# A change to a kernel

A Trainium2 kernel in raw Bass. Each change is traced through the code before it is run; then its result is given, and at the end why.

## The inputs

From the reference program:

~~~python
kernel_name = 'mk_adaln_attn_ffn_d1_seqx_r8_3b5f33'
~~~

The reference program's inputs, by name, type and shape:

~~~text
x: float32 [32, 128, 128]
cond_512: float32 [32, 64]
L0_cond_weight: float32 [128, 128]
L0_cond_bias: float32 [128]
L0_cond_affine_w: float32 [128, 64]
L0_cond_affine_b: float32 [128]
L0_attn_Wq: float32 [128, 1024]
L0_attn_Wk: float32 [128, 256]
L0_attn_Wv: float32 [128, 256]
L0_attn_Wpost: float32 [1024, 128]
L0_cond2_k_aff_w: float32 [128, 64]
L0_cond2_k_aff_b: float32 [128]
L0_cond2_k_w: float32 [128, 128]
L0_cond2_k_b: float32 [128]
L0_cond2_o_aff_w: float32 [128, 64]
L0_cond2_o_aff_b: float32 [128]
L0_cond2_o_w: float32 [128, 128]
L0_cond2_o_b: float32 [128]
L0_ffn_gate_w: float32 [8, 128]
L0_ffn_W1: float32 [8, 128, 128]
L0_ffn_b1: float32 [8, 128]
L0_ffn_W2: float32 [8, 128, 128]
L0_ffn_b2: float32 [8, 128]
~~~

## The kernel

This version passes the check below. Parts that the changes do not touch are left out, as marked.

~~~python
from contextlib import ExitStack
import numpy as np
import concourse.bass as bass
from concourse import mybir
F32 = mybir.dt.float32
BF16 = mybir.dt.bfloat16
I32 = mybir.dt.int32
ALU = mybir.AluOpType
ACT = mybir.ActivationFunctionType
AX = mybir.AxisListType
P = 128
BATCH = 32
TOKENS = BATCH * P
COND = 64
GROUPS, HPG, KEY = 4, 4, 64
HEADS = GROUPS * HPG
PAIRS = GROUPS // 2
# ... lines 18 to 20 left out
EXPERTS = 8
CAP = int(1.25 * TOKENS / EXPERTS)
QUAD = 4
# ... lines 24 to 28 left out
EARLY, RECENT = range(BATCH - QUAD), range(BATCH - QUAD, BATCH)
LOOP_FROM, LOOP_TO = 4, BATCH - 2
def build(nc, xT, condT, aff_wT, aff_b, mod_wT, mod_b, wq, wk, wv, wpost, gate_wT,
          w1, b1T, w2, b2, out):
    ctx = ExitStack()
    with ctx:
        def sb(name, shape, dt=F32):
            return ctx.enter_context(nc.sbuf_tensor(name, shape, dt))
        def pb(name, shape, dt=F32):
            return ctx.enter_context(nc.psum_tensor(name, shape, dt))
        def sem(name):
            return ctx.enter_context(nc.semaphore(name))
        x_all = sb("x_all", [P, TOKENS])
        tok_all = sb("tok_all", [P, TOKENS])
        acc_all = sb("acc_all", [P, BATCH, P])
# ... lines 44 to 51 stand in the diff
        cond_sb = sb("cond_sb", [COND, BATCH])
        affw_sb = sb("affw_sb", [COND, 3, P])
        affb_sb = sb("affb_sb", [P, 3])
        modw_sb = sb("modw_sb", [P, 3, P])
        modb_sb = sb("modb_sb", [P, 3])
        wq_sb = sb("wq_sb", [P, HEADS * KEY])
        wk_sb = sb("wk_sb", [P, GROUPS * KEY])
        wv_sb = sb("wv_sb", [P, GROUPS * KEY])
# ... lines 60 to 65 left out
        style = sb("style", [P, 3, BATCH])
        demod = sb("demod", [P, 3, BATCH])
# ... lines 68 to 72 left out
        newton = sb("newton", [P, 3, BATCH])
        xs = sb("xs", [P, 2, P])
        y_raw = sb("y_raw", [P, P])
        yT = sb("yT", [P, P])
        qT = sb("qT", [P, 2, PAIRS, HPG, P])
        q16 = sb("q16", [P, 2, PAIRS, HPG, P], BF16)
# ... lines 79 to 86 stand in the diff
        attT = sb("attT", [P, CHUNKS, P])
        x1s = sb("x1s", [P, P])
        kxT = sb("kxT", [P, P])
        kx2 = sb("kx2", [P, 2, 2 * P])
        pair = sb("pair", [P, SHIFTS, P])
        score = sb("score", [P, MH, 2 * MH])
# ... lines 93 to 100 left out
        mix = sb("mix", [P, P])
        mixT = sb("mixT", [P, P])
# ... lines 103 to 126 left out
        bank_s = pb("bank_s", [P, HPG, P])
        bank_t = [pb(f"bank_t{i}", [P, HPG, P]) for i in range(2)]
        bank_a = [pb(f"bank_a{i}", [P, 512]) for i in range(2)]
        misc = [pb(f"misc{i}", [P, QUAD, P]) for i in range(3)]
# ... lines 131 to 135 left out
        s_ld_mod, s_ld_modw, s_ld_x0, s_ld_x, s_ld_qkv = (sem("ld_mod"), sem("ld_modw"), sem("ld_x0"),
                                                         sem("ld_x"), sem("ld_qkv"))
        s_ld_post, s_ld_ffn = sem("ld_post"), sem("ld_ffn")
        s_out = sem("out_written")
        s_const, s_blank, s_zero, s_warm = sem("const"), sem("blank"), sem("zero"), sem("warm")
        s_style_mm, s_style, s_sq, s_power_mm = sem("style_mm"), sem("style"), sem("sq"), sem("power_mm")
        s_power, s_root, s_demod = sem("power"), sem("root"), sem("demod")
        s_xs, s_y_mm, s_y_raw, s_yT, s_xy = sem("xs"), sem("y_mm"), sem("y_raw"), sem("yT"), sem("xy")
        s_q_mm, s_q, s_kv_mm, s_k, s_v = sem("q_mm"), sem("q"), sem("kv_mm"), sem("k"), sem("v")
        s_q16, s_k16 = sem("q16"), sem("k16")
# ... lines 146 to 152 stand in the diff
        s_pair, s_score, s_twice, s_mirror = sem("pair"), sem("score"), sem("twice"), sem("mirror")
        s_hmax, s_shifted, s_weight = sem("hmax"), sem("shifted"), sem("weight")
        s_hden, s_hrden, s_lo, s_hi = sem("hden"), sem("hrden"), sem("lo"), sem("hi")
        s_msum, s_mix, s_mixT_mm, s_mixT = sem("msum"), sem("mix"), sem("mixT_mm"), sem("mixT")
        s_o_mm, s_tok, s_log_mm, s_log = sem("o_mm"), sem("tok"), sem("log_mm"), sem("log")
        s_rt, s_rt_exp, s_cnt_mm, s_gT_mm, s_gT = sem("rt"), sem("rt_exp"), sem("cnt_mm"), sem("gT_mm"), sem("gT")
        s_b2_mm, s_b2 = sem("b2_mm"), sem("b2")
        s_gate_now, s_w2_now, s_b1 = sem("gate_now"), sem("w2_now"), sem("b1")
        s_w1, s_h_mm, s_h, s_e_mm = sem("w1"), sem("h_mm"), sem("h"), sem("e_mm")
        s_e = sem("e")
        ROUTE_STEPS = {}
        def n(b):
            return b + 1
        def need(eng, s, v):
            if not (isinstance(v, int) and v <= 0):
# ... lines 168 to 188 stand in the diff
            with eng.Fori(LOOP_FROM // 2, LOOP_TO // 2) as two:
                slot(two * 2, 0)
                slot(two * 2 + 1, 1)
            for s in range(LOOP_TO, BATCH + 3):
                slot(s, s % 2)
        def s_is(s, number):
            return isinstance(s, int) and s == number
        def late(s):
# ... lines 197 to 204 stand in the diff
            V = nc.vector
# ... lines 206 to 216 stand in the diff
            dve.wait_ge(s_ld_modw, 16)
            V.tensor_tensor(modw_sq[:, :, :], modw_sb[:, :, :], modw_sb[:, :, :], ALU.mult).then_inc(s_sq, 1)
            dve.wait_ge(s_style, 3)
            V.tensor_tensor(style_sq[:, :, :], style[:, :, :], style[:, :, :], ALU.mult).then_inc(s_sq, 1)
            dve.wait_ge(s_power_mm, 1)
            V.tensor_scalar(power[:, :, :], misc[1][:, 0, 0:3 * BATCH].rearrange("p (m b) -> p m b", m=3),
                            EPS, None, ALU.add).then_inc(s_power, 1)
            dve.wait_ge(s_root, 1)
            V.reciprocal(inv_root[:, :, :], root[:, :, :]).then_inc(s_demod, 1)
            dve.wait_ge(s_demod, 1)
            V.tensor_tensor(newton[:, :, :], inv_root[:, :, :], inv_root[:, :, :], ALU.mult).then_inc(s_demod, 1)
            dve.wait_ge(s_demod, 2)
            V.tensor_tensor(newton[:, :, :], newton[:, :, :], power[:, :, :], ALU.mult).then_inc(s_demod, 1)
            dve.wait_ge(s_demod, 3)
            V.tensor_scalar(newton[:, :, :], newton[:, :, :], -0.5, 1.5, ALU.mult, ALU.add).then_inc(s_demod, 1)
            dve.wait_ge(s_demod, 4)
            V.tensor_tensor(demod[:, :, :], newton[:, :, :], inv_root[:, :, :], ALU.mult).then_inc(s_demod, 1)
            dve.wait_ge(s_zero, 4)
            dve.wait_ge(s_owned, 3)
# ... lines 236 to 243 stand in the diff
                V.reciprocal(recip_den[:, g % 2, :].unsqueeze(2), att_bank(g)[:, :, KEY:KEY + 1]).then_inc(s_rden, 1)
            def normalise(s, g):
                need(dve, s_attT_mm, 2 * n(s - 1))
                dve.wait_ge(s_rden, 4 * s + g + 1)
                V.tensor_tensor(att[:, HPG * g:HPG * (g + 1), :], att_bank(g)[:, :, 0:KEY],
                                recip_den[:, g % 2, :].unsqueeze(2).to_broadcast([P, HPG, KEY]),
                                ALU.mult).then_inc(s_att, 1)
# ... lines 251 to 271 left out
            def second_choice(tiles, exps):
# ... lines 273 to 275 left out
                step(V.scalar_tensor_tensor(out=rs, in0=fi, scalar=-2.0, in1=gt, op0=ALU.mult, op1=ALU.add))
                step(V.tensor_reduce(top, rs, AX.X, ALU.max))
                step(V.tensor_tensor(cd, rs, over_e(top), ALU.is_equal))
                step(V.tensor_tensor(cd, cd, over_t(rank8, tiles), ALU.mult))
                step(V.tensor_reduce(key_, cd, AX.X, ALU.max))
                step(V.tensor_tensor(ch, over_t(rank8, tiles), over_e(key_), ALU.is_equal))
                step(V.tensor_tensor(ch, ch, fi, ALU.add))
            def slot(s, j):
# ... lines 284 to 294 stand in the diff
                    V.tensor_tensor(mix_lo[:, :, :].rearrange("p r (h e) -> p r h e", e=MD),
                                    weight[:, jd, 0:MH // 2, :].unsqueeze(3).to_broadcast([P, MH // 2, MH, MD]),
                                    bass.AP(kx2, jd * 2 * P, [[4 * P, P], [MD, MH // 2], [MD, MH], [1, MD]]),
                                    ALU.mult).then_inc(s_lo, 1)
                if D:
                    V.tensor_reduce(h_den[:, :], weight[:, jd, :, :].rearrange("p r h -> p h r"), AX.X,
                                    ALU.add).then_inc(s_hden, 1)
                    dve.wait_ge(s_lo, 4 * d + 1)
                    V.tensor_tensor(mix_lo[:, 0:4, :], mix_lo[:, 0:4, :], mix_lo[:, 4:8, :], ALU.add).then_inc(s_lo, 1)
                if C:
                    dve.wait_ge(s_post_mm, n(c))
                    dve.wait_ge(s_xy, n(c))
                    V.tensor_tensor(x_all[:, col(c)], misc[2][:, 0, :], x_all[:, col(c)], ALU.add).then_inc(s_x1T, 1)
                if D:
# ... lines 309 to 311 left out
                    V.tensor_tensor(mix_lo[:, 0:2, :], mix_lo[:, 0:2, :], mix_lo[:, 2:4, :], ALU.add).then_inc(s_lo, 1)
                    dve.wait_ge(s_lo, 4 * d + 3)
                    V.tensor_tensor(mix_lo[:, 0, :], mix_lo[:, 0, :], mix_lo[:, 1, :], ALU.add).then_inc(s_lo, 1)
                def mixed():
                    if D:
                        dve.wait_ge(s_lo, 4 * d + 4)
                        dve.wait_ge(s_hi, 4 * d + 4)
                        V.tensor_tensor(mix_sum[:, :], mix_lo[:, 0, :], mix_hi[:, 0, :], ALU.add).then_inc(s_msum, 1)
# ... lines 320 to 322 left out
                        V.tensor_tensor(mix[:, :].rearrange("p (h e) -> p h e", e=MD),
                                        mix_sum[:, :].rearrange("p (h e) -> p h e", e=MD),
                                        h_rden[:, :].unsqueeze(2).to_broadcast([P, MH, MD]), ALU.mult).then_inc(s_mix, 1)
                def head_scores():
                    if H:
                        dve.wait_ge(s_pair, n(h))
                        need(dve, s_shifted, n(h - 1))
                        V.tensor_reduce(score[:, 0:SHIFTS, 0:MH], pair[:, :, :].rearrange("p r (h e) -> p r h e", e=MD),
                                        AX.X, ALU.add).then_inc(s_score, 1)
# ... lines 332 to 335 left out
                    if H:
                        dve.wait_ge(s_twice, n(h))
                        top = MH // 2 - 1
                        V.tensor_reduce(score[:, SHIFTS:MH, 0:MH],
                                        bass.AP(score, top * (2 * MH - 1) + MH,
                                                [[2 * MH * MH, P], [-(2 * MH - 1), top], [1, MH], [1, 1]]),
                                        AX.X, ALU.max).then_inc(s_mirror, 1)
# ... lines 343 to 352 left out
                if late(s):
                    head_scores()
                    mixed()
                    if s == BATCH + 2:
                        second_choice(EARLY, 1)
                else:
                    mixed()
                    head_scores()
                if s_is(s, BATCH + 1):
# ... lines 362 to 398 stand in the diff
            second_choice(RECENT, 2)
            ROUTE_STEPS["count"] = step(V.tensor_reduce(count[:, :], chosen[:, :, :].rearrange("p t e -> p e t"),
                                                        AX.X, ALU.add))
            step(V.tensor_reduce(r_key[:, :], gates[:, :, :], AX.X, ALU.add))
            step(V.reciprocal(r_max[:, :], r_key[:, :]))
            step(V.tensor_tensor(gates[:, :, :], gates[:, :, :], over_e(r_max[:, :]), ALU.mult))
            step(V.tensor_tensor(gates[:, :, :], gates[:, :, :], chosen[:, :, :], ALU.mult))
            dve.wait_ge(s_cnt_mm, 1)
            step(V.tensor_scalar(keep[:, :], misc[0][:, 0, 0:EXPERTS], float(CAP), None, ALU.is_le))
# ... lines 408 to 425 left out
            for q in range(QUADS):
                dve.wait_ge(s_b2_mm, q + 1)
                t = acc_all[:, q * QUAD:(q + 1) * QUAD, :]
                V.tensor_tensor(t, t, bank_b[q % len(bank_b)], ALU.add).then_inc(s_b2, 1)
            dve.wait_ge(s_b2, QUADS)
            with dve.Fori(0, runs) as k:
                with dve.Fori(0, QUADS // 2) as two:
                    q = two * 2
                    for i in range(2):
                        dve.wait_ge(s_gate_now, k + 1)
                        dve.wait_ge(s_e_mm, k * QUADS + q + i + 1)
                        for t in range(QUAD):
# ... lines 438 to 440 left out
                            V.scalar_tensor_tensor(out=row, in0=bank_e[i][:, t, :], scalar=gate, in1=row,
                                                   op0=ALU.mult, op1=ALU.add).then_inc(s_e, 1)
        @block.sync
        def _(sp):
# ... lines 445 to 447 left out
            sp.dma_start(modw_sb[:, :, :], mod_wT).then_inc(s_ld_modw, 16)
            half = TOKENS // 2
# ... lines 450 to 453 left out
            sp.dma_start(x_all[:, QUAD * P:half], xT[:, QUAD * P:half]).then_inc(s_ld_x, 16)
            sp.dma_start(x_all[:, half:TOKENS], xT[:, half:TOKENS]).then_inc(s_ld_x, 16)
# ... lines 456 to 460 left out
            sp.wait_ge(s_zero, 2)
# ... lines 462 to 471 left out
        def _(pe):
            mm = nc.tensor.matmul
            pe.wait_ge(s_ld_mod, 64)
            for m in range(3):
                last = mm(misc[0][:, 0, m * BATCH:(m + 1) * BATCH], affw_sb[:, m, :], cond_sb[:, :],
                          start=(m == 0), stop=True, skip_group_check=True)
            last.then_inc(s_style_mm, 1)
            pe.wait_ge(s_sq, 2)
            for m in range(3):
                last = mm(misc[1][:, 0, m * BATCH:(m + 1) * BATCH], modw_sq[:, m, :], style_sq[:, m, :],
                          start=(m == 0), stop=True, skip_group_check=True)
            last.then_inc(s_power_mm, 1)
# ... lines 484 to 493 stand in the diff
                    last = mm(bank_s[:, w, :], q16[rows, j, g // 2, w, :], k16[rows, j, g // 2, :],
                              start=(w == 0), stop=True, skip_group_check=True)
# ... lines 496 to 504 stand in the diff
                        rows = slice(KEY * half, KEY * (half + 1))
                        last = mm(bank_t[half][:, w:w + 2, :], kT[rows, j, p, :], qT[rows, j, p, w:w + 2, :],
                                  start=False, stop=True, skip_group_check=True)
                        if w == HPG - 2:
                            last.then_inc(s_t_mm, 1)
            def attend(s, j, g):
                pe.wait_ge(s_prob, 4 * s + g + 1)
                need(pe, s_att, 4 * s + g - 1)
                for w in range(HPG):
                    last = mm(att_bank(g)[:, w, :], prob[:, g % 2, w, :], v1[:, j, g, :],
# ... lines 515 to 521 stand in the diff
                last.then_inc(s_q_mm, 1)
            def att_transpose(b, half):
                pe.wait_ge(s_att, 4 * b + 2 * half + 2)
                for c in range(4 * half, 4 * half + 4):
                    last = nc.tensor.transpose(misc[1 + half][:, c % 4, :],
                                               att[:, 2 * c:2 * c + 2, :].rearrange("p h e -> p (h e)"),
                                               ident[:, :])
                last.then_inc(s_attT_mm, 1)
            early_ends = (0, 6, 10, 15, 20, 24, len(EARLY))
            parts_early = [EARLY[a:b] for a, b in zip(early_ends, early_ends[1:])]
# ... lines 532 to 537 stand in the diff
                              skip_group_check=True)
                last.then_inc(s_log_mm, 1)
            def x1_transpose(quads):
                pe.wait_ge(s_x1T, BATCH)
                for q in quads:
                    need(pe, s_x1n, q - 3)
                    for t in range(QUAD):
                        last = nc.tensor.transpose(bank_x[q % 4][:, t, :], x_all[:, col(q * QUAD + t)], ident[:, :])
                    last.then_inc(s_x1n_mm, 1)
            def slot(s, j):
                a, c, h, d = s + 1, s - 1, s - 2, s - 3
                A, B, C, H, D = has(a), has(s), has(c), has(h), has(d)
                ja = 1 - j
# ... lines 551 to 574 stand in the diff
                    pe.wait_ge(s_attT, 2 * n(c))
                    for k in range(CHUNKS):
# ... lines 577 to 641 stand in the diff
            slots(pe, slot)
            pe.wait_ge(s_log, 2)
            pe.wait_ge(s_rt, ROUTE_STEPS["count"])
            mm(misc[0][:, 0, 0:EXPERTS], ones[:, :], count[:, :], start=True, stop=True).then_inc(s_cnt_mm, 1)
            x1_transpose(range(QUADS // 2, QUADS))
            pe.wait_ge(s_rt, ROUTE_STEPS["gates"])
            for i in range(2):
                src = gates[:, i * 16:(i + 1) * 16, :].rearrange("p t e -> p (t e)")
                last = nc.tensor.transpose(misc[1][:, i, :], src, ident[:, :])
            last.then_inc(s_gT_mm, 1)
# ... lines 652 to 663 left out
            def output(k, q, i):
# ... lines 665 to 667 left out
                for t in range(QUAD):
                    last = mm(bank_e[i][:, t, :], hT[:, i, t * P:(t + 1) * P],
                              w2_run[:, bass.ds(k, 1), :].rearrange("p a f -> p (a f)"),
                              start=(t == 0), stop=True, skip_group_check=True)
                last.then_inc(s_e_mm, 1)
            pe.wait_ge(s_tok, BATCH)
# ... lines 674 to 689 left out
        def _(act):
            def f(out_, in_, func=ACT.Copy, **kw):
                return nc.scalar.activation(out_, in_, func, **kw)
            act.wait_ge(s_zero, 1)
# ... lines 694 to 697 left out
            gains = (1.0 / COND ** 0.5, 1.0, 1.0)
            for m in range(3):
                f(style[:, m, :], misc[0][:, 0, m * BATCH:(m + 1) * BATCH], ACT.Identity,
                  bias=affb_sb[:, m:m + 1], scale=gains[m]).then_inc(s_style, 1)
            act.wait_ge(s_power, 1)
# ... lines 703 to 709 stand in the diff
                f(prob[:, g % 2, :, :], bank_t[g % 2][:, :, :], ACT.Exp, scale=KEY_SCALE).then_inc(s_prob, 1)
            def copy_q(b, j, half):
# ... lines 712 to 718 stand in the diff
                f(attT[:, 4 * half:4 * half + 4, :], misc[1 + half][:, :, :]).then_inc(s_attT, 1)
            def route_exp(tiles):
                act.wait_ge(s_rt, ROUTE_STEPS["exp", tiles[0]])
                f(gates[:, tiles[0]:tiles[-1] + 1, :], rest[:, tiles[0]:tiles[-1] + 1, :], ACT.Exp).then_inc(s_rt_exp, 1)
            def copy_logits(tiles, products):
                act.wait_ge(s_log_mm, products)
                bank = bank_s if tiles[0] in EARLY else misc[0]
                cols = slice(tiles[0] * EXPERTS, (tiles[-1] + 1) * EXPERTS)
                f(logits[:, tiles[0]:tiles[-1] + 1, :].rearrange("p t e -> p (t e)"),
                  bank[:, :, :].rearrange("p w f -> p (w f)")[:, cols]).then_inc(s_log, 1)
# ... lines 729 to 732 left out
            def narrow_q(b, j, half):
                act.wait_ge(s_q, 2 * b + half + 1)
                need(act, s_s_mm, 4 * n(b - 2))
                f(q16[:, j, half, :, :], qT[:, j, half, :, :]).then_inc(s_q16, 1)
            def slot(s, j):
                a, c, h, d = s + 1, s - 1, s - 2, s - 3
                A, B, C, H, D = has(a), has(s), has(c), has(h), has(d)
                ja, jc, jh, jd = 1 - j, 1 - j, j, 1 - j
                def head_weights():
                    if H:
                        act.wait_ge(s_shifted, n(h))
                        need(act, s_mix, n(h - 2))
                        need(act, s_hi, 4 * n(h - 2))
                        f(weight[:, jh, :, :], shifted[:, :, :], ACT.Exp, scale=MIX_SCALE).then_inc(s_weight, 1)
                if late(s):
                    head_weights()
                if s_is(s, BATCH + 1):
# ... lines 750 to 763 stand in the diff
                    act.wait_ge(s_demod, 5)
# ... lines 765 to 770 stand in the diff
                    act.wait_ge(s_demod, 5)
# ... lines 772 to 821 stand in the diff
            route_exp(RECENT)
            copy_x1(range(QUADS))
            act.wait_ge(s_gT_mm, 1)
            f(gatesT[:, :, :], misc[1][:, 0:2, :]).then_inc(s_gT, 1)
            def set_expert(k, e):
                f(gate_run[:, bass.ds(k, 1), :].rearrange("p a t -> p (a t)"),
                  gates[:, :, bass.ds(e, 1)].rearrange("p t a -> p (t a)")).then_inc(s_gate_now, 1)
                f(w2_run[:, bass.ds(k, 1), :], w2_sb[:, bass.ds(e, 1), :]).then_inc(s_w2_now, 1)
            def set_hidden(e):
                f(b1_now[:, :], b1_sb[:, bass.ds(e, 1)]).then_inc(s_b1, 1)
                f(w1_now[:, :], w1_sb[:, bass.ds(e, 1), :].rearrange("p a f -> p (a f)")).then_inc(s_w1, 1)
            def relu(count, i):
                act.wait_ge(s_h_mm, count)
                f(hT[:, i, :], bank_t[i][:, :, :].rearrange("p t f -> p (t f)"), ACT.Relu,
                  bias=b1_now[:, :]).then_inc(s_h, 1)
# ... lines 837 to 845 left out
            with act.Fori(0, runs) as k:
# ... lines 847 to 852 left out
                act.wait_ge(s_demod, 5)
                set_hidden(e)
                act.wait_ge(s_b1, k + 2)
                for i in range(2):
                    relu(k * QUADS + (QUADS + 1 + i), i)
        @block.gpsimd
# ... lines 859 to 874 stand in the diff
                A, B, C, H, D = has(a), has(s), has(c), has(h), has(d)
                ja, jc, jh, jd = 1 - j, 1 - j, j, 1 - j
                def xs_of(b, jb):
                    need(pool, s_y_mm, n(b - 2))
                    pool.wait_ge(s_style, 3)
                    G.tensor_tensor(xs[:, jb, :], x_all[:, col(b)],
                                    style[:, 0, bass.ds(b, 1)].to_broadcast([P, P]), ALU.mult).then_inc(s_xs, 1)
                if D:
                    pool.wait_ge(s_weight, n(d))
                    need(pool, s_msum, n(d - 1))
                    G.tensor_tensor(mix_hi[:, :, :].rearrange("p r (h e) -> p r h e", e=MD),
                                    weight[:, jd, MH // 2:MH, :].unsqueeze(3).to_broadcast([P, MH // 2, MH, MD]),
                                    bass.AP(kx2, jd * 2 * P + MD * MH // 2,
                                            [[4 * P, P], [MD, MH // 2], [MD, MH], [1, MD]]),
                                    ALU.mult).then_inc(s_hi, 1)
                    for i, r in enumerate((4, 2, 1)):
# ... lines 891 to 910 stand in the diff
                    G.tensor_tensor(pair[:, :, :],
                                    bass.AP(kx2, jc * 2 * P, [[4 * P, P], [0, SHIFTS], [1, P]]),
                                    bass.AP(kx2, jc * 2 * P, [[4 * P, P], [MD, SHIFTS], [1, P]]),
                                    ALU.mult).then_inc(s_pair, 1)
                if isinstance(s, int) and s == -2:
                    pool.wait_ge(s_ld_x0, 16)
                if isinstance(s, int) and s + 2 == QUAD:
# ... lines 918 to 920 left out
                if isinstance(s, int) and s == 0:
                    for e in range(EXPERTS):
                        G.memset(index8[:, e:e + 1], float(e))
                        last = G.memset(rank8[:, e:e + 1], float(EXPERTS - e))
                    last.then_inc(s_const, 1)
                    pool.wait_ge(s_const, 3)
# ... lines 927 to 955 left out
~~~

## The check

Each version is built for the chip and then run in the instruction-level simulator with its race detector on. The run must end, and the outputs must be finite and agree with the reference within bounds. A version can fail by a data race, a semaphore race, a deadlock, NaN or inf, wrong values, a read of memory that it has not written, or a refusal by the build. The simulator fills memory that was never written with NaN and refuses most reads of bytes that still belong to an earlier tile. The race detector takes semaphore waits and drains, with what follows from them, as order. Queue order serves between TensorE's matmuls and transposes, except in the row-tile case below; on another engine it does not order a compute instruction's write after an earlier compute instruction's read, whatever the distance. It also counts as data races, when nothing orders them, two engines on one PSUM bank and 32-partition quadrant, reads included; two matmuls from different row tiles of one tiling mode into one bank and quadrant; and two Pool instructions in which different Q7 cores both read or both write the same 16 partitions, the cores being counted from each operand's start partition. A wait on an engine's compute instruction covers its earlier compute instructions. Most reads of SBUF or PSUM bytes last written under another tensor's name are refused, padding included.

## Change 1, to the kernel above

~~~diff
--- before.py
+++ after.py
@@ -44,8 +44,8 @@
         logits = sb("logits", [P, BATCH, EXPERTS])
         ident = sb("ident", [P, P])
         ones = sb("ones", [P, P])
-        own_head = sb("own_head", [P, HEADS])
-        own_w = sb("own_w", [P, HPG])
+        ident16 = sb("ident16", [P, P], BF16)
+        own_head = sb("own_head", [P, PAIRS, 2, HPG])
         own_g = sb("own_g", [P, GROUPS])
         g_rows = sb("g_rows", [P, GROUPS, P], BF16)
         neg_diag = sb("neg_diag", [P, 2, HPG, P], BF16)
@@ -79,8 +79,7 @@
         kT = sb("kT", [P, 2, PAIRS, P])
         k16 = sb("k16", [P, 2, PAIRS, P], BF16)
         v1 = sb("v1", [P, 2, GROUPS, KEY + 1])
-        row_max = sb("row_max", [P, P])
-        neg_max = sb("neg_max", [P, P])
+        row_max = sb("row_max", [P, HPG, P], BF16)
         prob = sb("prob", [P, 2, HPG, P])
         recip_den = sb("recip_den", [P, 2, HPG])
         att = sb("att", [P, HEADS, KEY])
@@ -146,7 +145,7 @@
         s_s_mm, s_max, s_t_mm, s_prob = sem("s_mm"), sem("max"), sem("t_mm"), sem("prob")
         s_av_mm, s_rden, s_att = sem("av_mm"), sem("rden"), sem("att")
         s_neg_mm, s_neg = sem("neg_mm"), sem("neg")
-        s_own, s_owned = sem("own"), sem("owned")
+        s_owned = sem("owned")
         s_attT_mm, s_attT = sem("attT_mm"), sem("attT")
         s_post_mm, s_x1T, s_x1s, s_kx_mm, s_kxT = sem("post_mm"), sem("x1T"), sem("x1s"), sem("kx_mm"), sem("kxT")
         s_kxn_mm, s_kx2, s_x1n_mm, s_x1n = sem("kxn_mm"), sem("kx2"), sem("x1n_mm"), sem("x1n")
@@ -168,21 +167,6 @@
                 eng.wait_ge(s, v)
         def has(b):
             return not isinstance(b, int) or 0 <= b < BATCH
-        def bank_users(bank, s):
-            a, c, h, d = s + 1, s - 1, s - 2, s - 3
-            return ((("q0", a, [(s_q, 2 * a + 1)]), ("q1", a, [(s_q, 2 * a + 2)]),
-                     ("kv", a, [(s_v, n(a)), (s_k, n(a))]), ("y", a + 1, [(s_y_raw, n(a + 1))])),
-                    (("att0", c, [(s_attT, 2 * c + 1)]), ("neg", s, [(s_neg, n(s))]), ("kx", c, [(s_kxT, n(c))]),
-                     ("kxn", c, [(s_kx2, n(c))]), ("o", d, [(s_tok, n(d))])),
-                    (("att1", c, [(s_attT, 2 * c + 2)]), ("post", c, [(s_x1T, n(c))]), ("mix", d, [(s_mixT, n(d))])))[bank]
-        def bank_free(eng, bank, s, use):
-            now = bank_users(bank, s)
-            at = [u[0] for u in now].index(use)
-            for _, b, readers in (*reversed(now[:at]), *reversed(bank_users(bank, s - 1))):
-                if has(b):
-                    for sm, v in readers:
-                        eng.wait_ge(sm, v)
-                    return
         def slots(eng, slot):
             for s in range(-2, LOOP_FROM):
                 slot(s, s % 2)
@@ -197,8 +181,8 @@
             return isinstance(s, int) and s > BATCH
         def col(b):
             return bass.ds(b * P, P)
-        def qkv_bank(b, use):
-            return misc[("q0", "q1", "kv").index(use)] if s_is(b, 0) else misc[0]
+        def max_row(g):
+            return KEY * (g % 2) + HPG * (g // 2)
         block = ctx.enter_context(nc.Block())
         @block.vector
         def _(dve):
@@ -206,11 +190,10 @@
             V.memset(ones[:, :], 1.0).then_inc(s_zero, 1)
             V.memset(b2_rows[:, :, :], 0.0).then_inc(s_zero, 1)
             V.memset(v1[:, :, :, :], 1.0).then_inc(s_zero, 1)
-            V.memset(row_max[:, :], 0.0).then_inc(s_zero, 1)
+            V.memset(row_max[:, :, :], 0.0).then_inc(s_zero, 1)
             dve.wait_ge(s_const, 2)
-            V.tensor_reduce(own_w[:, :], own_head[:, :].rearrange("p (g w) -> p w g", w=HPG), AX.X,
-                            ALU.add).then_inc(s_owned, 1)
-            V.tensor_reduce(own_g[:, :], own_head[:, :].rearrange("p (g w) -> p g w", w=HPG), AX.X,
+            V.tensor_copy(ident16[:, :], ident[:, :]).then_inc(s_owned, 1)
+            V.tensor_reduce(own_g[:, :], own_head[:, :, :, :].rearrange("p i h w -> p (i h) w"), AX.X,
                             ALU.add).then_inc(s_owned, 1)
             dve.wait_ge(s_owned, 2)
             V.tensor_copy(g_rows[:, :, :], own_g[:, :].unsqueeze(2).to_broadcast([P, GROUPS, P])).then_inc(s_owned, 1)
@@ -236,8 +219,8 @@
             def group_max(s, g):
                 dve.wait_ge(s_s_mm, 4 * s + g + 1)
                 need(dve, s_neg_mm, n(s - 1))
-                V.tensor_reduce(row_max[:, KEY + HPG * g:KEY + HPG * (g + 1)], bank_s[:, :, :], AX.X,
-                                ALU.max).then_inc(s_max, 1)
+                V.tensor_reduce(bass.AP(row_max, max_row(g), [[HPG * P, P], [P + 1, HPG]]).unsqueeze(2),
+                                bank_s[:, :, :], AX.X, ALU.max).then_inc(s_max, 1)
             def invert(s, g):
                 dve.wait_ge(s_av_mm, 4 * s + g + 1)
                 need(dve, s_att, 4 * s + g - 1)
@@ -284,11 +267,11 @@
                 a, c, h, d = s + 1, s - 1, s - 2, s - 3
                 A, B, C, H, D = has(a), has(s), has(c), has(h), has(d)
                 ja, jc, jh, jd = 1 - j, 1 - j, j, 1 - j
-                if B:
-                    group_max(s, 3)
                 if A:
                     dve.wait_ge(s_yT, n(a))
                     V.tensor_tensor(x_all[:, col(a)], x_all[:, col(a)], yT[:, :], ALU.add).then_inc(s_xy, 1)
+                if B:
+                    group_max(s, 3)
                 if D:
                     dve.wait_ge(s_weight, n(d))
                     need(dve, s_mix, n(d - 1))
@@ -362,37 +345,28 @@
                     dve.wait_ge(s_log, 1)
                     dve.wait_ge(s_const, 3)
                     first_choice(EARLY)
-                if A:
-                    dve.wait_ge(s_k, n(a))
-                    need(dve, s_s_mm, 4 * n(a - 2))
-                    V.tensor_copy(k16[:, ja, :, :], kT[:, ja, :, :]).then_inc(s_k16, 1)
                 if B:
                     invert(s, 0)
-                if B:
                     normalise(s, 0)
-                if B:
                     invert(s, 1)
-                if A:
-                    group_max(a, 0)
-                if B:
                     normalise(s, 1)
-                if A:
-                    group_max(a, 1)
-                if B:
-                    invert(s, 2)
-                if B:
-                    normalise(s, 2)
-                if A:
-                    group_max(a, 2)
-                if B:
-                    invert(s, 3)
-                if B:
-                    normalise(s, 3)
                 if has(a + 1):
                     dve.wait_ge(s_y_raw, n(a + 1))
                     need(dve, s_kv_mm, n(a))
                     need(dve, s_xy, n(a))
                     V.tensor_scalar(yT[:, :], y_raw[:, :], CLAMP, -CLAMP, ALU.min, ALU.max).then_inc(s_yT, 1)
+                if A:
+                    group_max(a, 0)
+                if B:
+                    invert(s, 2)
+                    normalise(s, 2)
+                if A:
+                    group_max(a, 1)
+                if B:
+                    invert(s, 3)
+                    normalise(s, 3)
+                if A:
+                    group_max(a, 2)
             slots(dve, slot)
             dve.wait_ge(s_log, 2)
             first_choice(RECENT)
@@ -484,10 +458,12 @@
             pe.wait_ge(s_power, 1)
             pe.wait_ge(s_const, 1)
             pe.wait_ge(s_owned, 3)
-            pe.wait_ge(s_blank, 3)
+            pe.wait_ge(s_zero, 4)
             pe.wait_ge(s_ld_qkv, 48)
             def scores(s, j, g):
                 need(pe, s_max, 4 * s + g)
+                if g == 0:
+                    need(pe, s_neg, s)
                 pe.wait_ge(s_q16, 2 * s + g // 2 + 1)
                 rows = slice(KEY * (g % 2), KEY * (g % 2 + 1))
                 for w in range(HPG):
@@ -496,9 +472,10 @@
                 last.then_inc(s_s_mm, 1)
             def scores_t(s, j, p):
                 need(pe, s_prob, 4 * s + 2 * p)
-                pe.wait_ge(s_own, n(s))
+                pe.wait_ge(s_neg, n(s))
                 for half in range(2):
-                    mm(bank_t[half][:, :, :], g_rows[:, 2 * p + half, :], neg_diag[:, j, :, :],
+                    rows = slice(KEY * half, KEY * (half + 1))
+                    mm(bank_t[half][:, :, :], g_rows[rows, 2 * p + half, :], neg_diag[rows, j, :, :],
                        start=True, stop=True, skip_group_check=True)
                 for w in range(0, HPG, 2):
                     for half in range(2):
@@ -515,7 +492,7 @@
                               start=(w == 0), stop=True, skip_group_check=True)
                 last.then_inc(s_av_mm, 1)
             def queries(b, half):
-                bank = qkv_bank(b, ("q0", "q1")[half])
+                bank = misc[half]
                 for c in range(4 * half, 4 * half + 4):
                     last = mm(bank[:, c % 4, :], wq_sb[:, c * P:(c + 1) * P], yT[:, :],
                               start=(c % 4 == 0), stop=True, skip_group_check=True)
@@ -532,6 +509,8 @@
             def gate_logits(tiles):
                 bank = bank_s if tiles[0] in EARLY else misc[0]
                 pe.wait_ge(s_tok, tiles[-1] + 1)
+                if tiles[0] == EARLY[0]:
+                    pe.wait_ge(s_neg, BATCH)
                 for b in tiles:
                     last = mm(bank[:, :, :].rearrange("p w f -> p (w f)")[:, b * EXPERTS:(b + 1) * EXPERTS],
                               tok_all[:, col(b)], gate_sb[:, :], start=(b in (EARLY[0], RECENT[0])), stop=True,
@@ -551,24 +530,35 @@
                 if s_is(s, BATCH + 2):
                     gate_logits(RECENT[:-1])
                 if C:
-                    bank_free(pe, 1, s, "att0")
+                    if s_is(c, 0):
+                        pe.wait_ge(s_q, 2 * n(s))
+                    need(pe, s_kx2, c)
                     att_transpose(c, 0)
+                if A:
+                    pe.wait_ge(s_yT, n(a))
+                    if has(d - 1):
+                        pe.wait_ge(s_tok, d)
+                    queries(a, 0)
                 if B:
                     scores(s, j, 3)
                 if C:
-                    bank_free(pe, 2, s, "att1")
+                    need(pe, s_x1T, c)
+                    if has(d - 1):
+                        pe.wait_ge(s_mixT, d)
                     att_transpose(c, 1)
                 if s_is(s, BATCH):
                     gate_logits(parts_early[2])
                 if A:
-                    pe.wait_ge(s_yT, n(a))
-                    queries(a, 0)
-                if B:
-                    bank_free(pe, 1, s, "neg")
+                    if C:
+                        pe.wait_ge(s_attT, 2 * c + 1)
+                    need(pe, s_q, 2 * a)
+                    queries(a, 1)
+                if B:
                     pe.wait_ge(s_max, 4 * s + 4)
-                    nc.tensor.transpose(misc[1][:, 0, :], row_max[:, :], ident[:, :]).then_inc(s_neg_mm, 1)
-                if s_is(s, BATCH - 1):
-                    gate_logits(parts_early[0])
+                    for w in range(HPG):
+                        last = mm(bank_s[:, w, :], row_max[:, w, :], ident16[:, :],
+                                  start=(w == 0), stop=True, skip_group_check=True)
+                    last.then_inc(s_neg_mm, 1)
                 if C:
                     if isinstance(s, int) and c == 0:
                         pe.wait_ge(s_ld_post, 32)
@@ -577,65 +567,69 @@
                         last = mm(misc[2][:, 0, :], wpost_sb[:, k, :], attT[:, k, :],
                                   start=(k == 0), stop=(k == CHUNKS - 1))
                     last.then_inc(s_post_mm, 1)
+                if s_is(s, BATCH - 1):
+                    gate_logits(parts_early[0])
                 if s_is(s, BATCH):
                     gate_logits(parts_early[3])
                 if B:
                     scores_t(s, j, 0)
                 if A:
-                    if not s_is(a, 0):
-                        bank_free(pe, 0, s, "q1")
-                    queries(a, 1)
-                if C:
-                    bank_free(pe, 1, s, "kx")
-                    pe.wait_ge(s_x1s, n(c))
-                    mm(misc[1][:, 0, :], modw_sb[:, 1, :], x1s[:, :], start=True, stop=True).then_inc(s_kx_mm, 1)
-                if s_is(s, BATCH):
-                    gate_logits(parts_early[4])
-                if C:
-                    pe.wait_ge(s_kxT, n(c))
-                    nc.tensor.transpose(misc[1][:, 0, :], kxT[:, :], ident[:, :]).then_inc(s_kxn_mm, 1)
-                if D:
-                    bank_free(pe, 2, s, "mix")
-                    pe.wait_ge(s_mix, n(d))
-                    nc.tensor.transpose(misc[2][:, 0, :], mix[:, :], ident[:, :]).then_inc(s_mixT_mm, 1)
-                if s_is(s, BATCH):
-                    gate_logits(parts_early[5])
-                if B:
-                    attend(s, j, 0)
-                if s_is(s, BATCH - 1):
-                    gate_logits(parts_early[1])
-                if A:
-                    if not s_is(a, 0):
-                        bank_free(pe, 0, s, "kv")
-                    bank = qkv_bank(a, "kv")
+                    pe.wait_ge(s_q, 2 * a + 1)
+                    bank = misc[0]
                     for i in range(2):
                         mm(bank[:, i, :], wk_sb[:, i * P:(i + 1) * P], yT[:, :],
                            start=(i == 0), stop=True, skip_group_check=True)
                     mm(bank[:, 2:4, :].rearrange("p a f -> p (a f)"), yT[:, :], wv_sb[:, :], start=False,
                        stop=True, skip_group_check=True).then_inc(s_kv_mm, 1)
+                if C:
+                    if A:
+                        pe.wait_ge(s_q, 2 * a + 2)
+                    pe.wait_ge(s_x1s, n(c))
+                    mm(misc[1][:, 0, :], modw_sb[:, 1, :], x1s[:, :], start=True, stop=True).then_inc(s_kx_mm, 1)
+                if s_is(s, BATCH):
+                    gate_logits(parts_early[4])
+                if B:
+                    attend(s, j, 0)
+                if s_is(s, BATCH - 1):
+                    gate_logits(parts_early[1])
+                if B:
+                    attend(s, j, 1)
+                if C:
+                    pe.wait_ge(s_kxT, n(c))
+                    nc.tensor.transpose(misc[1][:, 0, :], kxT[:, :], ident[:, :]).then_inc(s_kxn_mm, 1)
+                if has(a + 1):
+                    if A:
+                        pe.wait_ge(s_v, n(a))
+                        pe.wait_ge(s_k16, n(a))
+                    pe.wait_ge(s_xs, n(a + 1))
+                    mm(misc[0][:, 0, :], modw_sb[:, 0, :], xs[:, j, :], start=True, stop=True).then_inc(s_y_mm, 1)
                 if D:
-                    bank_free(pe, 1, s, "o")
-                    pe.wait_ge(s_mixT, n(d))
-                    mm(misc[1][:, 0, :], modw_sb[:, 2, :], mixT[:, :], start=True, stop=True).then_inc(s_o_mm, 1)
-                if B:
-                    attend(s, j, 1)
+                    if C:
+                        pe.wait_ge(s_x1T, n(c))
+                    need(pe, s_mixT, d)
+                    pe.wait_ge(s_mix, n(d))
+                    nc.tensor.transpose(misc[2][:, 0, :], mix[:, :], ident[:, :]).then_inc(s_mixT_mm, 1)
+                if s_is(s, BATCH):
+                    gate_logits(parts_early[5])
                 if B:
                     scores_t(s, j, 1)
                 if A:
                     pe.wait_ge(s_k16, n(a))
                     scores(a, ja, 0)
+                if D:
+                    pe.wait_ge(s_mixT, n(d))
+                    if has(a + 1):
+                        pe.wait_ge(s_y_raw, n(a + 1))
+                    need(pe, s_tok, d)
+                    mm(misc[0][:, 0, :], modw_sb[:, 2, :], mixT[:, :], start=True, stop=True).then_inc(s_o_mm, 1)
+                if B:
+                    attend(s, j, 2)
                 if A:
                     scores(a, ja, 1)
                 if B:
-                    attend(s, j, 2)
+                    attend(s, j, 3)
                 if A:
                     scores(a, ja, 2)
-                if B:
-                    attend(s, j, 3)
-                if has(a + 1):
-                    bank_free(pe, 0, s, "y")
-                    pe.wait_ge(s_xs, n(a + 1))
-                    mm(misc[0][:, 0, :], modw_sb[:, 0, :], xs[:, j, :], start=True, stop=True).then_inc(s_y_mm, 1)
                 if s_is(s, BATCH + 2):
                     gate_logits(RECENT[-1:])
                     x1_transpose(range(QUADS // 2))
@@ -703,7 +697,6 @@
             f(root[:, :, :], power[:, :, :], ACT.Sqrt).then_inc(s_root, 1)
             act.wait_ge(s_demod, 5)
             act.wait_ge(s_zero, 4)
-            act.wait_ge(s_blank, 3)
             def exp_scores(s, g):
                 act.wait_ge(s_t_mm, 4 * s + g + 1)
                 need(act, s_av_mm, 4 * s + g - 1)
@@ -712,7 +705,7 @@
                 act.wait_ge(s_q_mm, 2 * b + half + 1)
                 need(act, s_t_mm, 4 * n(b - 2))
                 need(act, s_q16, n(b - 2))
-                f(qT[:, j, half, :, :], qkv_bank(b, ("q0", "q1")[half])[:, :, :]).then_inc(s_q, 1)
+                f(qT[:, j, half, :, :], misc[half][:, :, :]).then_inc(s_q, 1)
             def copy_att(b, half):
                 need(act, s_post_mm, n(b - 1))
                 act.wait_ge(s_attT_mm, 2 * b + half + 1)
@@ -750,14 +743,19 @@
                     route_exp(EARLY)
                 if C:
                     copy_att(c, 0)
+                if A:
+                    copy_q(a, ja, 0)
+                if C:
                     copy_att(c, 1)
+                if A:
+                    narrow_q(a, ja, 0)
                 if B:
                     act.wait_ge(s_neg_mm, n(s))
-                    need(act, s_own, n(s - 1))
-                    f(neg_max[KEY:KEY + HEADS, :], misc[1][KEY:KEY + HEADS, 0, :], scale=-1.0).then_inc(s_neg, 1)
-                if A:
-                    copy_q(a, ja, 0)
-                    narrow_q(a, ja, 0)
+                    need(act, s_t_mm, 4 * n(s - 2))
+                    f(neg_diag[:, j, :, :], bank_s[:, :, :], scale=-1.0).then_inc(s_neg, 1)
+                if A:
+                    copy_q(a, ja, 1)
+                    narrow_q(a, ja, 1)
                 if C:
                     act.wait_ge(s_x1T, n(c))
                     need(act, s_kx_mm, n(c - 1))
@@ -765,6 +763,11 @@
                     f(x1s[:, :], x_all[:, col(c)], scale=style[:, 1, bass.ds(c, 1)]).then_inc(s_x1s, 1)
                 if B:
                     exp_scores(s, 0)
+                    exp_scores(s, 1)
+                if A:
+                    act.wait_ge(s_kv_mm, n(a))
+                    need(act, s_t_mm, 4 * n(a - 2))
+                    f(kT[:, ja, :, :], misc[0][:, 0:2, :]).then_inc(s_k, 1)
                 if C:
                     act.wait_ge(s_kx_mm, n(c))
                     need(act, s_kxn_mm, n(c - 1))
@@ -772,50 +775,40 @@
                     f(kxT[:, :], misc[1][:, 0, :], ACT.Identity, scale=demod[:, 1, bass.ds(c, 1)],
                       bias=modb_sb[:, 1:2]).then_inc(s_kxT, 1)
                 if A:
-                    copy_q(a, ja, 1)
-                if B:
-                    exp_scores(s, 1)
+                    need(act, s_s_mm, 4 * n(a - 2))
+                    f(k16[:, ja, :, :], misc[0][:, 0:2, :]).then_inc(s_k16, 1)
+                    need(act, s_av_mm, 4 * n(a - 2))
+                    f(v1[:, ja, :, 0:KEY],
+                      misc[0][:, 2:4, :].rearrange("p a (g e) -> p (a g) e", e=KEY)).then_inc(s_v, 1)
                 if C:
                     act.wait_ge(s_kxn_mm, n(c))
                     need(act, s_lo, 4 * n(c - 2))
                     need(act, s_hi, 4 * n(c - 2))
                     f(kx2[:, jc, :].rearrange("p (r f) -> p r f", r=2),
                       misc[1][:, 0:1, :].to_broadcast([P, 2, P])).then_inc(s_kx2, 1)
-                if D:
-                    act.wait_ge(s_mixT_mm, n(d))
-                    need(act, s_o_mm, n(d - 1))
-                    act.wait_ge(s_style, 3)
-                    f(mixT[:, :], misc[2][:, 0, :], scale=style[:, 2, bass.ds(d, 1)]).then_inc(s_mixT, 1)
-                if A:
-                    act.wait_ge(s_kv_mm, n(a))
-                    need(act, s_t_mm, 4 * n(a - 2))
-                    need(act, s_k16, n(a - 2))
-                    f(kT[:, ja, :, :], qkv_bank(a, "kv")[:, 0:2, :]).then_inc(s_k, 1)
-                if A:
-                    narrow_q(a, ja, 1)
-                if s_is(s, BATCH):
-                    copy_logits(EARLY, 6)
-                if not late(s):
-                    head_weights()
-                if A:
-                    need(act, s_av_mm, 4 * n(a - 2))
-                    f(v1[:, ja, :, 0:KEY],
-                      qkv_bank(a, "kv")[:, 2:4, :].rearrange("p a (g e) -> p (a g) e", e=KEY)).then_inc(s_v, 1)
-                if B:
-                    exp_scores(s, 2)
-                if D:
-                    act.wait_ge(s_o_mm, n(d))
-                    act.wait_ge(s_demod, 5)
-                    f(tok_all[:, col(d)], misc[1][:, 0, :], ACT.Identity, scale=demod[:, 2, bass.ds(d, 1)],
-                      bias=modb_sb[:, 2:3]).then_inc(s_tok, 1)
-                if B:
-                    exp_scores(s, 3)
                 if has(a + 1):
                     act.wait_ge(s_y_mm, n(a + 1))
                     need(act, s_yT, n(a))
                     act.wait_ge(s_demod, 5)
                     f(y_raw[:, :], misc[0][:, 0, :], ACT.Identity, scale=demod[:, 0, bass.ds(a + 1, 1)],
                       bias=modb_sb[:, 0:1]).then_inc(s_y_raw, 1)
+                if D:
+                    act.wait_ge(s_mixT_mm, n(d))
+                    need(act, s_o_mm, n(d - 1))
+                    act.wait_ge(s_style, 3)
+                    f(mixT[:, :], misc[2][:, 0, :], scale=style[:, 2, bass.ds(d, 1)]).then_inc(s_mixT, 1)
+                if s_is(s, BATCH):
+                    copy_logits(EARLY, 6)
+                if not late(s):
+                    head_weights()
+                if B:
+                    exp_scores(s, 2)
+                    exp_scores(s, 3)
+                if D:
+                    act.wait_ge(s_o_mm, n(d))
+                    act.wait_ge(s_demod, 5)
+                    f(tok_all[:, col(d)], misc[0][:, 0, :], ACT.Identity, scale=demod[:, 2, bass.ds(d, 1)],
+                      bias=modb_sb[:, 2:3]).then_inc(s_tok, 1)
                 if s_is(s, BATCH + 2):
                     copy_logits(RECENT, 8)
             slots(act, slot)
@@ -859,16 +852,14 @@
         def _(pool):
             G = nc.gpsimd
             G.memset(ident[:, :], 0.0).then_inc(s_blank, 1)
-            G.memset(own_head[:, :], 0.0).then_inc(s_blank, 1)
+            G.memset(own_head[:, :, :, :], 0.0).then_inc(s_blank, 1)
             pool.wait_ge(s_blank, 2)
             G.affine_select(out=ident[:, :], in_=ident[:, :], compare_op=ALU.not_equal, fill=1.0, base=0,
                             pattern=[[-1, P]], channel_multiplier=1).then_inc(s_const, 1)
-            G.affine_select(out=own_head[:, :], in_=own_head[:, :], compare_op=ALU.not_equal, fill=1.0, base=-KEY,
-                            pattern=[[-1, HEADS]], channel_multiplier=1).then_inc(s_const, 1)
+            G.affine_select(out=own_head[:, :, :, :], in_=own_head[:, :, :, :], compare_op=ALU.not_equal, fill=1.0,
+                            base=0, pattern=[[-HPG, PAIRS], [-KEY, 2], [-1, HPG]],
+                            channel_multiplier=1).then_inc(s_const, 1)
             pool.wait_ge(s_const, 2)
-            G.memset(neg_diag[:, :, :, :], 0.0).then_inc(s_blank, 1)
-            pool.wait_ge(s_blank, 3)
-            pool.wait_ge(s_owned, 3)
             pool.wait_ge(s_style, 3)
             def slot(s, j):
                 a, c, h, d = s + 1, s - 1, s - 2, s - 3
@@ -891,20 +882,6 @@
                         pool.wait_ge(s_hi, 4 * d + i + 1)
                         G.tensor_tensor(mix_hi[:, 0:r, :], mix_hi[:, 0:r, :], mix_hi[:, r:2 * r, :],
                                         ALU.add).then_inc(s_hi, 1)
-                if B:
-                    pool.wait_ge(s_neg, n(s))
-                    pool.wait_ge(s_const, 2)
-                    rows = slice(KEY, KEY + HEADS)
-                    if D:
-                        pool.wait_ge(s_hi, 4 * n(d))
-                    else:
-                        pool.wait_ge(s_xs, n(s + 1))
-                    need(pool, s_t_mm, 4 * n(s - 2))
-                    G.tensor_tensor(neg_diag[rows, j, :, :],
-                                    neg_max[rows, :].unsqueeze(1).to_broadcast([HEADS, HPG, P]),
-                                    own_w[rows, :].unsqueeze(2).to_broadcast([HEADS, HPG, P]),
-                                    ALU.mult).then_inc(s_own, 1)
-                    pool.wait_ge(s_own, n(s))
                 if C:
                     pool.wait_ge(s_kx2, n(c))
                     need(pool, s_score, n(c - 1))
~~~

### Trace

1. Hunks in order.
- Buffers: `own_w`, `neg_max` go; `ident16` (bf16) arrives; `own_head` becomes [P,2,2,4]; `row_max` becomes bf16 [P,4,128]; semaphore `s_own` goes.
- `bank_users`, `bank_free`, `qkv_bank` go; `max_row(g)` arrives.
- DVE setup: `ident16` copy, new `own_g` reduce. `group_max` writes a diagonal. In `slot`, the `k16` copy goes, and `yT` and `group_max` move.
- PE: the max transpose goes to `bank_s` as four matmuls; bias matmuls use 64 rows; q1 moves to `misc[1]`, o to `misc[0]`; waits are written out by hand.
- ACT: writes `neg_diag` from `bank_s` and `k16` from `misc[0]`; new order.
- Pool: new `own_head` select; the `neg_diag` memset and the masked product go.

2. Do the indices agree? The select is zero where p = 4i + 64h + w, and g = 2i+h under `"p i h w -> p (i h) w"`. `max_row(g)` = 64(g%2)+4(g//2), so head w of g sits on row `max_row(g)+w`. For g=3 that is rows 68..71. `group_max` writes offset `max_row(g)` + 129w, meaning row w, column `max_row(g)+w`; the largest is 68+387 = 455 of 512. The matmul gives `bank_s[m,w,q] = row_max[q,w,m]`. The bias product sums `own_g[m,g]*neg_diag[m,w,q]` over rows of the proper half, leaving exactly −max for (g,w,q). The algebra closes.

3. Is every byte written first? `row_max` is memset whole, `s_zero` 4, awaited by PE and DVE. The four matmuls have M=128, N=128, so all of `bank_s` is written, and ACT writes all of `neg_diag[:, j]`; the old blank is not needed. `ident16` is `s_owned` 1, and PE waits for 3. Operands are bf16 with bf16. The reduce writes bf16, but it is a max, not a sum, and the old bias was rounded to bf16 in `neg_diag` too. The extra `unsqueeze(2)` keeps the element count at 4 per partition. Growth is 256 bytes for `ident16`, less what goes.

4. `bank_s` across engines. `scores(s,3)` waits `s_max` 4s+3; the new matmuls wait 4s+4; ACT waits `s_neg_mm` s+1; `scores(a,0)` waits `s_neg` a = s+1. DVE's next read waits on `s_s_mm` after that. For s=0: `s_max` 4, `s_neg_mm` 1, `s_neg` 1, then `s_s_mm` 5. The next `row_max` write waits `need(dve, s_neg_mm, n(s - 1))`. `neg_diag[:, j]` is rewritten after `s_t_mm` 4(s-1), the last reader of that parity. Early logits reach `bank_s` in slot 31 after `pe.wait_ge(s_neg, BATCH)`; ACT produces 32 earlier in its slot 31 from matmuls PE issued earlier. Closed.

5. Do row tiles meet in one bank? Bias and score matmuls with rows 0..63 go to `bank_t[0]`, rows 64..127 to `bank_t[1]`. In `bank_s`, `scores` alternates row tiles, but each g waits for the preceding maximum. No pair is left unordered.

6. `misc[0]`: q0(a), kv(a), y(a+1), o(d).
- q0 in slot 4 waits `s_tok` 1, the read of o(0). In slots up to 3 the last user is y(a), covered by `s_yT` n(a).
- kv waits `s_q` 2a+1. y waits `s_v` and `s_k16` n(a), the last reads of kv.
- o waits `s_y_raw`. In slot 30 `has(a + 1)` is false and the last user is kv(31). Does anything cover the `v1` read? The wait `s_mixT` n(27) is on an ACT instruction later than `v1` of 31 in the same slot, and it covers earlier ones. In slots 31 to 34 `s_tok` d covers o(d-1). Closed.

7. `misc[1]`: att0(c), q1(a), kx(c), kxn(c). att0 waits `s_kx2` c; at c=0 it waits `s_q` 4, the read of q1(1). q1 waits `s_attT` 2c+1, or `s_q` 2a in slots -1 and 0; q1(0) follows the power read by `pe.wait_ge(s_power, 1)`. kx waits `s_q` 2a+2, or in slot 32 `s_attT` 64 already awaited. kxn waits `s_kxT`. All ordered.

8. `misc[2]`: att1 waits `s_mixT` d, or `s_x1T` c before any mix. post waits `s_attT` 2n(c). mix waits `s_x1T` n(c), which is DVE's read, and in slots 33 and 34 `s_mixT` d. No two-engine overlap.

9. The tail of `misc[0]`: slot 34 first puts logits of tiles 28..30 in columns 224..247, then o(31) writes columns 0..127 with start, then tile 31 writes columns 248..255 with start off. Does o destroy the logits? The Trainium skill's PSUM page states that `first_mm` clears bits of the bank, not data. Nothing accumulates into 224..247 afterwards, and tile 31 finds clear bits and overwrites. ACT reads tok before the last logits (`s_tok` 32) and logits after `s_log_mm` 8. Values stand.

10. Deadlock, middle slot s=10. PE: att0(9), q0(11), scores(10,3), att1(9), q1(11), then `s_max` 44. DVE reaches that after the x add, whose `yT` came in slot 9. ACT meets copy_att 0, copy_q 0, copy_att 1, narrow_q 0, neg in the same order as PE produces them. post leads to x1T, then ACT x1s, which PE's kx needs; before kx PE issues `scores_t` and kv, whose inputs are ready.
ACT then takes prob 41 and 42, kT, kxT, k16, v1; PE issues attend 0 and 1, kxn, y. Pool's `pair` needs kx2(9), produced before y is needed, so `xs(12)` can follow either side of it; its printed guard is `s_y_mm` n(b-2). DVE's `yT(12)` needs only y_raw(12), after norms 0 and 1. Next come scores(11,0), o(7) after mixT, attend 2, scores(11,1) needing `s_max` 45, issued on DVE right after `yT`, attend 3 needing att 42, and scores(11,2) needing `s_max` 46, which needs attend 2 and scores(11,1) first. No cycle.

11. First and last slots. Slot -2: only y(0), its `xs` having waited for `s_style`. Slot -1: q0, q1, kv, y(1), scores(0,0..2); DVE's `yT(1)` needs `s_kv_mm` 1 and `s_xy` 1, both earlier. Slot 31: A is off, and neg matmuls and logits run. Slot 32: parts 2..5 need `s_tok` up to 28, reached in slot 30. No unmet wait.

12. Waits lost with removed blocks. DVE loses `s_k`, which guarded only its own `k16` copy; ACT now reads PSUM and keeps `s_s_mm` 4n(a-2). `scores_t` reads `kT` of s: `s_neg` n(s) is later on ACT than `s_k` n(s), so it is covered. Pool loses the `s_neg` and `s_hi` waits; `mix_hi` keeps `s_msum`, and `pair` keeps `s_kx2` and `s_score`. The Pool operands that started at partition 64 are gone, and the remaining printed ones start at 0. `yT` keeps `s_kv_mm` and `s_xy`, `y_raw` keeps `s_yT`. Every semaphore still has one incrementing engine: `s_k16` now ACT only. The lines of `bank_x` are left out; the tail's earlier users of `misc` and `bank_s` are all read by then.

13. Weighing: no printed access is unordered, no bias row is misplaced and no wait is unreachable. The riskiest new access is o(d) in `misc[0]`, in slot 30 over kv(31), closed by `pe.wait_ge(s_mixT, n(d))`, and in slot 34 beside the logits, closed by bits-only clearing. A small doubt remains over the builder's view of the bf16 reduce. The forecast is a pass.

Verdict before the run: it passes the check (chance of passing: 86 in 100).

### Result

The version passed the check. It also gave the right result on a Trainium2 chip.

## Why change 1 passed

A near version failed with a data race:

~~~text
PsumBankConflict: PSUM bank conflict (core 0): Activation READ(misc2) and the earlier PE WRITE(misc2) both use PSUM bank 7, partitions 0-31, and nothing orders them: the earlier instruction is PE instruction #2459 and engine Activation is only synchronized with PE instructions through #2458.
Prior Instruction I-2005 :  PE Matmult wait:S[mix]>=28 out=[dt.float32@misc2_set+384:[[512, 128], [1, 128]]] in=[dt.float32@ident_set:[[128, 128], [1, 128]], dt.float32@mix_set:[[128, 128], [1, 128]]] start_tensor_calc=True stop_tensor_calc=True is_transpose=True tile_size=(128, 128) tile_position=(0, 0)  update:S[mixT_mm]++1
[cut]
~~~

From that version to this one (the hunks that bear on the fault; 5 others are left out):

~~~diff
--- before.py
+++ after.py
@@ -580,6 +583,8 @@
                        stop=True, skip_group_check=True).then_inc(s_kv_mm, 1)
                 if C:
+                    if A:
+                        pe.wait_ge(s_q, 2 * a + 2)
                     pe.wait_ge(s_x1s, n(c))
-                    mm(misc[2][:, 1, :], modw_sb[:, 1, :], x1s[:, :], start=True, stop=True).then_inc(s_kx_mm, 1)
+                    mm(misc[1][:, 0, :], modw_sb[:, 1, :], x1s[:, :], start=True, stop=True).then_inc(s_kx_mm, 1)
                 if s_is(s, BATCH):
                     gate_logits(parts_early[4])
@@ -592,5 +597,5 @@
                 if C:
                     pe.wait_ge(s_kxT, n(c))
-                    nc.tensor.transpose(misc[2][:, 2, :], kxT[:, :], ident[:, :]).then_inc(s_kxn_mm, 1)
+                    nc.tensor.transpose(misc[1][:, 0, :], kxT[:, :], ident[:, :]).then_inc(s_kxn_mm, 1)
                 if has(a + 1):
                     if A:
@@ -600,7 +605,9 @@
                     mm(misc[0][:, 0, :], modw_sb[:, 0, :], xs[:, j, :], start=True, stop=True).then_inc(s_y_mm, 1)
                 if D:
+                    if C:
+                        pe.wait_ge(s_x1T, n(c))
                     need(pe, s_mixT, d)
                     pe.wait_ge(s_mix, n(d))
-                    nc.tensor.transpose(misc[2][:, 3, :], mix[:, :], ident[:, :]).then_inc(s_mixT_mm, 1)
+                    nc.tensor.transpose(misc[2][:, 0, :], mix[:, :], ident[:, :]).then_inc(s_mixT_mm, 1)
                 if s_is(s, BATCH):
                     gate_logits(parts_early[5])
@@ -780,5 +786,5 @@
                     need(act, s_hi, 4 * n(c - 2))
                     f(kx2[:, jc, :].rearrange("p (r f) -> p r f", r=2),
-                      misc[2][:, 2:3, :].to_broadcast([P, 2, P])).then_inc(s_kx2, 1)
+                      misc[1][:, 0:1, :].to_broadcast([P, 2, P])).then_inc(s_kx2, 1)
                 if has(a + 1):
                     act.wait_ge(s_y_mm, n(a + 1))
@@ -791,5 +797,5 @@
                     need(act, s_o_mm, n(d - 1))
                     act.wait_ge(s_style, 3)
-                    f(mixT[:, :], misc[2][:, 3, :], scale=style[:, 2, bass.ds(d, 1)]).then_inc(s_mixT, 1)
+                    f(mixT[:, :], misc[2][:, 0, :], scale=style[:, 2, bass.ds(d, 1)]).then_inc(s_mixT, 1)
                 if s_is(s, BATCH):
                     copy_logits(EARLY, 6)
~~~

`misc[0]` to `misc[2]` are now shared by hand-written waits where `bank_free` had derived them. The tightest place is inside a slot, before `scores_t(s, j, 1)`: PE transposes `kxT`, then `mix`, while ACT is still evacuating the first.

The near version put both in `misc[2]`, at `misc[2][:, 2, :]` and `misc[2][:, 3, :]`. The message names the PE write: wait `S[mix]>=28`, offset 384, so the mix transpose of d = 27 in slot 30. `has(a + 1)` is false there, so no y matmul stands between it and the `kxT` transpose. ACT was synchronised only through #2458. The reading instruction is cut off; likely it is the `kx2` copy, which of PE's semaphores waits only for `s_kxn_mm`. Nothing made the mix transpose wait for `s_kx2`, and disjoint columns do not help.

Here kx and kxn use `misc[1][:, 0, :]`, and `kx2` is read there. The next PE writer of `misc[1]`, att0, waits `need(pe, s_kx2, c)`. The mix transpose is in `misc[2]`, behind `pe.wait_ge(s_x1T, n(c))` and `need(pe, s_mixT, d)`.

The deciding rule, that two engines on one bank and 32-partition quadrant need an order, reads included, stands in the message and on the Trainium skill's PSUM page.

The trace in hindsight. The forecast was right. Steps 7 and 8 decided it: `kxn` is freed by `s_kx2`, `mix` by `s_x1T` and `s_mixT`.

Step 10 is false in "needs only y_raw(12)": DVE also has `need(dve, s_kv_mm, n(a))` and `need(dve, s_xy, n(a))`, both 12 for a = 11. Both come earlier in slot 10, so no cycle follows.

Step 3 miscounts the growth: `row_max` also grows from 512 to 1024 bytes per partition, which the loss of `neg_max` (512) balances, so the net is 256 bytes less the 16 of `own_w`.

Step 7 covers kx without A only "in slot 32"; slot 31 is alike, with `s_attT` at 62.

Steps 10 and 12 rested partly on left-out lines: the place of Pool's `xs_of` calls, and the other users of the banks. The pass settles the doubt over the bf16 maximum reduce and the build.

To carry over. When hand-written waits replace a bank-ownership table in PSUM, list for each bank every user in issue order, and check that each PE write waits for the last reader on another engine, whatever the columns, including end slots where an intervening matmul drops out.
